# A change to a kernel

A Trainium2 kernel in raw Bass. Each change is traced through the code before it is run; then its result is given, and at the end why.

## The inputs

The reference program's inputs, by name, type and shape:

~~~text
x: float32 [4, 128, 512]
ctx_768: float32 [4, 2048, 384]
mask_BxS_bf1: bool [4, 128]
mask_BxS2_bf1: bool [4, 2048]
L0_xattn_Wq: float32 [512, 128]
L0_xattn_Wk: float32 [384, 128]
L0_xattn_Wv: float32 [384, 512]
L0_xattn_W_film_in: float32 [512, 1024]
L0_xattn_b_film_in: float32 [1024]
L0_xattn_W_film_out: float32 [512, 1024]
L0_xattn_b_film_out: float32 [1024]
L0_xattn_g_norm_in: float32 [512]
L0_xattn_b_norm_in: float32 [512]
L0_xattn_g_norm_out: float32 [512]
L0_xattn_b_norm_out: float32 [512]
L0_xattn_g_ffn: float32 [512]
L0_xattn_b_ffn: float32 [512]
L0_xattn_W1: float32 [512, 2048]
L0_xattn_b1: float32 [2048]
L0_xattn_W2: float32 [2048, 512]
L0_xattn_b2: float32 [512]
L0_xattn_log_dt: float32 [512]
L0_xattn_A_re: float32 [512, 64]
L0_xattn_A_im: float32 [512, 64]
L0_xattn_C_re: float32 [512, 64]
L0_xattn_C_im: float32 [512, 64]
L0_xattn_D_skip: float32 [512]
L0_xattn_mod_gate: float32 []
L0_attn_Wq: float32 [512, 512]
L0_attn_Wk: float32 [512, 512]
L0_attn_Wv: float32 [512, 512]
L0_attn_Wo: float32 [512, 512]
L0_ffn_gate_w: float32 [16, 512]
L0_ffn_w1: float32 [16, 512, 1024]
L0_ffn_w2: float32 [16, 1024, 512]
~~~

## The kernel

This version passes the check below. Parts that the changes do not touch are left out, as marked.

~~~python
import math
from contextlib import ExitStack
import numpy as np
import concourse.bass as bass
from concourse import mybir
P = 128
B, T, D = 4, 128, 512
G, DV = 2048, 384
XH, DH = 4, 32
TOPK = 32
NCH = 32
NST = 64
# ... lines 13 to 15 left out
KD = D // P
KV = DV // P
GC, GT = G // 512, G // P
NT = B * XH
LA, LB = 8, 16
# ... lines 21 to 35 left out
NPH, NSC = NT // 2, 5
# ... lines 37 to 48 left out
def shape_constants():
# ... lines 50 to 74 left out
    put("diag", (q[:, None] // LA % 4 == np.arange(4)[None, :]).astype(float))
# ... lines 76 to 87 left out
def build(nc, I, out, xrows, yrows, kdram):
# ... lines 89 to 91 left out
    with ctx:
# ... lines 93 to 98 left out
        S_ = Sems()
        X = sb("X", [P, B, D])
        XT = sb("XT", [P, B, D])
# ... lines 102 to 104 left out
        KA = sb("KA", [P, D])
        KP = sb("KP", [P, D])
        KB = sb("KB", [P, D])
        WQ = sb("WQ", [P, KD, P])
        WK = sb("WK", [P, KV, P])
        CCT = sb("CCT", [P, KV, B * T])
# ... lines 111 to 129 left out
        MG = sb("MG", [P, 1])
        DSK = sb("DSK", [P, KD])
        B1 = sb("B1", [P, HID // P])
        GFF = sb("GFF", [P, KD])
        BFF = sb("BFF", [P, KD])
        MV2 = sb("MV2", [P, B, 2])
        VE2 = sb("VE2", [P, B])
        RS2 = sb("RS2", [P, B])
        NB2 = sb("NB2", [P, B])
# ... lines 139 to 164 left out
        def at(off, *shape):
# ... lines 166 to 170 left out
            elif len(shape) == 3:
# ... lines 172 to 174 left out
        CXT = [at(6144, KV, 512), at(7680, KV, 512), at(0, KV, 512), at(1536, KV, 512)]
# ... lines 176 to 182 left out
        SA = [at(31744 + 512 * n, D) for n in range(4)] + [CCT[:, n, :] for n in range(3)] \
# ... lines 184 to 186 left out
        PM = at(31744, P, LA)
        PW = at(32768, P, LA)
        AL, UT, A1, A2 = (at(33792 + 512 * n, D) for n in range(4))
        ZA = at(35840, P, LA)
        MA = at(36864, P, LA)
        KRAW = QT[:, :].rearrange("p (a b) -> p a b", b=P)
        KTD, DTE, RDEN = KA, KA, KP
# ... lines 194 to 197 left out
        WV = at(11264, KV, D)
        WFI = [at(6144 + 2 * D * k, 2 * D) for k in range(KD)]
        WFO = [at(o, 2 * D) for o in (19456, 20480, 13312, 14336)]
        G_IN, B_IN = at(10240, D), at(10752, D)
        BFI, BFO = at(29696, 2, D), at(30720, 2, D)
        CTT, XL = at(15360, KD, B * T), at(17408, B, D)
# ... lines 204 to 220 left out
        H, HTL = CCT[:, 0:2, :].rearrange("p a b -> p (a b)"), CCT[:, 2, :]
# ... lines 222 to 224 left out
        Y = [XT[:, 0, :], XT[:, 1, :]]
        OWM, OWT = XT[:, 2, :], [XT[:, 3, :], KA[:, :]]
# ... lines 227 to 233 left out
        PS = ctx.enter_context(nc.psum_tensor("PS", [P, 8, 512], fp32))
        block = ctx.enter_context(nc.Block())
        class Chain:
            def __init__(self, eng, name):
                self.eng, self.sem, self.n = eng, S_[name], 0
            def __call__(self, ins):
                self.n += 1
                ins.then_inc(self.sem, 1)
                self.eng.wait_ge(self.sem, self.n)
        @block.sync
        def _(eng):
            def load(dst, src, sem):
                eng.dma_start(dst, src).then_inc(S_[sem], 16)
# ... lines 247 to 261 left out
            load(MU8[:, :].rearrange("p g -> p g"),
                 I["mask_ctx"].unsqueeze(0).broadcast_to([P // B, B, G]), "ld_mask")
# ... lines 264 to 273 left out
            load(MG[:, :], I["mod_gate"].partition_broadcast(P), "ld_small")
# ... lines 275 to 280 left out
            eng.dma_start(xrows[0:NSLOT, :].rearrange("(c p) d -> p c d", p=P),
                          ZRO.unsqueeze(1).broadcast_to([P, NXC, D])).then_inc(S_["st_zero"], 16)
# ... lines 283 to 296 left out
            eng.wait_ge(S_["s_ps"], GC * (NPH - 2))
            for k in range(KD):
                load(WFI[k], I["W_film_in"][k * P:(k + 1) * P, :], "ld_wfi")
            load(G_IN, I["g_in"].partition_broadcast(P), "ld_vin")
            load(B_IN, I["b_in"].partition_broadcast(P), "ld_vin")
            eng.wait_ge(S_["s_ps"], GC * NPH)
            load(WV[:, :, :], I["Wv"].rearrange("(k p) n -> p k n", p=P), "ld_wv")
# ... lines 304 to 308 left out
            eng.wait_ge(S_["masked"], NT - 2)
            for k in range(2):
                load(WFO[k], I["W_film_out"][k * P:(k + 1) * P, :], "ld_wfo")
            eng.wait_ge(S_["masked"], NT)
            for k in range(2, KD):
                load(WFO[k], I["W_film_out"][k * P:(k + 1) * P, :], "ld_wfo")
# ... lines 315 to 323 left out
            eng.wait_ge(S_["ct_ps"], KD + 1)
# ... lines 325 to 362 left out
        def _(eng):
# ... lines 364 to 367 left out
            def add_head(i):
# ... lines 369 to 371 left out
                eng.wait_ge(S_["masked"], i + 1)
# ... lines 373 to 391 left out
            def magnitudes(q):
                eng.wait_ge(S_["trig"], 2 * q + 1)
                eng.tensor_tensor(PM, ZA, MA, ALU.mult).then_inc(S_["pm"], 1)
                eng.wait_ge(S_["pm"], q + 1)
                for lo, hi in ((0, NST), (NST, 0)):
                    eng.dma_start(PW[hi:hi + NST], PM[lo:lo + NST]).then_inc(S_["swap"], 16)
# ... lines 398 to 401 left out
            def powers(q):
                eng.wait_ge(S_["swap"], 32 * (q + 1))
                a1, a2 = (v[:, q * P:(q + 1) * P].unsqueeze(2).broadcast_to([P, P, LA]) for v in (A1, A2))
                link(eng.tensor_tensor(PM, PM, a1, ALU.mult))
                link(eng.tensor_tensor(PW, PW, a2, ALU.mult))
                eng.tensor_tensor(PM, PM, PW, ALU.subtract).then_inc(S_["powers"], 1)
            def gains(b):
                eng.wait_ge(S_["xn"], b + 1)
                link(eng.tensor_tensor(XL[:, b, :], XL[:, b, :], G_IN, ALU.mult))
                eng.tensor_tensor(XL[:, b, :], XL[:, b, :], B_IN, ALU.add).then_inc(S_["xlg"], 1)
            def ratios():
                are, aim, cr, ci = (ABC[:, n, :] for n in range(4))
                tt, ts = eng.tensor_tensor, eng.tensor_scalar
                mul, add, sub = ALU.mult, ALU.add, ALU.subtract
# ... lines 416 to 423 left out
                link(tt(SA[1], SA[1], cr, sub))
                link(tt(SA[1], SA[1], RDEN[:, :], mul))
            def coefficients():
                tt, ts = eng.tensor_tensor, eng.tensor_scalar
                mul, add, sub = ALU.mult, ALU.add, ALU.subtract
# ... lines 429 to 439 left out
                link(tt(SA[2], SA[2], SA[4], sub))
                link(ts(A1, SA[2], c("sign"), 1.0, mul, mul))
                link(tt(SA[2], SA[0], SA[3], mul))
                link(tt(SA[4], SA[1], SA[6], mul))
                tt(A2, SA[2], SA[4], add).then_inc(S_["coef"], 1)
# ... lines 445 to 451 left out
            eng.wait_ge(S_["var"], 3)
            eng.tensor_tensor(RS2[:, :], VE2[:, :], c("mhalf"), ALU.pow).then_inc(S_["rstd"], 1)
            eng.wait_ge(S_["ld_mask"], 16)
            eng.tensor_scalar(MROW[:, :], MU8[:, :], -MASKED, MASKED, ALU.mult, ALU.add).then_inc(S_["mask_row"], 1)
            ratios()
            fractions(0)
            coefficients()
            for i in range(2, NT + 2):
                q, k = divmod(i, 4)
                if k == 0 and 1 <= q < 4:
                    powers(q - 1)
                add_head(i - 2)
                if k == 2 and 1 <= q < 4:
# ... lines 465 to 471 stand in the diff
                gains(b)
            eng.wait_ge(S_["gate"], 4)
            for b in range(B):
                eng.tensor_tensor(XT[:, b, :], XT[:, b, :], BFO[:, 1, :], ALU.add).then_inc(S_["xtb"], 1)
            eng.wait_ge(S_["ld_far"], 16)
            eng.tensor_scalar(IDB[:, :], ident, 1.0, None, ALU.mult).then_inc(S_["maskb"], 1)
            eng.tensor_scalar(CMB[:, :], c("causal"), 1.0, None, ALU.mult).then_inc(S_["maskb"], 1)
            eng.tensor_scalar(TRIB[:, :], c("tri"), 1.0, None, ALU.mult).then_inc(S_["maskb"], 1)
            for b in range(B):
                rstd(4 + b, b, b + 1)
            for b in range(B):
                rstd(8 + 2 * b, b, b + 1)
                rstd(9 + 2 * b, b, b + 1)
# ... lines 485 to 488 left out
            for b in range(B):
                for k in range(2):
                    eng.indirect_dma_start(xrows, bass.IndirectOffsetOnAxis(ap=SCU[:, b, k:k + 1], axis=0),
                                           XL[:, b, :], None).then_inc(S_["st_x"], 16)
# ... lines 493 to 501 left out
        def _(eng):
            link = Chain(eng, "act_chain")
            def columns(b, bank, ps, done):
                eng.wait_ge(S_[ps], b + 1)
                eng.activation(TT[:, :, b * T:(b + 1) * T], PS[:, bank, :].rearrange("p (a b) -> p a b", b=T),
                               ACT.Copy).then_inc(S_[done], 1)
            def context_keys(b, chunks):
                for k in chunks:
                    n = GC * b + k
                    eng.wait_ge(S_["kt_ps"], n + 1)
                    if k == 0 and b >= 2:
                        eng.wait_ge(S_["s_ps"], 2 * GC * (b - 1))
                    eng.activation(KT[b % 2][:, k * 512:(k + 1) * 512], PS[:, 4 + n % 2, :], ACT.Copy)\
                       .then_inc(S_["kt_sb"], 1)
            def scores(m, chunks):
                for k in chunks:
                    n = GC * m + k
                    eng.wait_ge(S_["s_ps"], n + 1)
                    for j in range(2):
                        i = 2 * m + j
                        if k == 0 and i >= NSC:
                            eng.wait_ge(S_["masked"], i - NSC + 1)
                        eng.activation(SC[i % NSC][:, k * 512:(k + 1) * 512], PS[:, 2 * (k % 2) + j, :], ACT.Copy)\
                           .then_inc(S_["s_sb"], 1)
            def exponentials(m):
                eng.wait_ge(S_["topk"], m + 1)
                pair = [(i, V32[:, i % 4, :], SM[:, i % 4, :]) for i in (2 * m, 2 * m + 1)]
                for i, v, a in pair:
                    link(eng.activation(a[:, 0:1], v[:, 0:1], ACT.Copy, scale=-SCALE))
                for i, v, a in pair:
                    link(eng.activation(EV[:, :], v, ACT.Exp, bias=a[:, 0:1], scale=SCALE, accum_out=a[:, 1:2]))
                for i, v, a in pair:
                    link(eng.activation(a[:, 2:3], a[:, 1:2], ACT.Ln, scale=float(XH)))
                for i, v, a in pair:
                    link(eng.activation(a[:, 3:4], a[:, 2:3], ACT.Identity, bias=a[:, 0:1], scale=-1.0))
                for i, v, a in pair:
                    if i >= 2:
                        eng.wait_ge(S_["added"], sums_until(i - 2))
                    eng.activation(W[i % 2], SC[i % NSC], ACT.Exp, bias=a[:, 3:4], scale=SCALE)\
                       .then_inc(S_["e_done"], 1)
            def attended_rows(b, part):
                for k in part:
                    eng.wait_ge(S_["at_ps"], 4 * b + k + 1)
                    if b and k == 0:
                        eng.wait_ge(S_["cc_ps"], b)
                    eng.activation(AT[:, 4 * k:4 * k + 4, :], PS[:, 5 + k % 2, :]
                                   .rearrange("p (a b) -> p a b", b=P), ACT.Copy).then_inc(S_["at_sb"], 1)
            def attended(b):
                eng.wait_ge(S_["cc_ps"], b + 1)
                eng.activation(CC[:, :], PS[:, 6, 0:DV], ACT.Copy, scale=TM[:, b:b + 1]).then_inc(S_["cc_sb"], 1)
                eng.wait_ge(S_["cct_ps"], b + 1)
                eng.activation(CCT[:, :, b * T:(b + 1) * T], PS[:, 6, 0:DV].rearrange("p (a b) -> p a b", b=P),
                               ACT.Copy).then_inc(S_["cct_sb"], 1)
# ... lines 555 to 577 stand in the diff
            def text_columns(b, bank):
                eng.wait_ge(S_["tr_ps"], b + 1)
                eng.activation(TT[:, :, b * T:(b + 1) * T], PS[:, bank, :].rearrange("p (a b) -> p a b", b=T),
                               ACT.Copy).then_inc(S_["tr_sb"], 1)
            eng.wait_ge(S_["ld_x"], 16)
            eng.dma_start(DTE[:, :], I["log_dt"].partition_broadcast(P)).then_inc(S_["ld_dt"], 16)
            for n, a in ((1, "A_im"), (0, "A_re")):
                for half in (0, NST):
                    eng.dma_start(ABC[half:half + NST, n, :], I[a]).then_inc(S_["ld_a"], 16)
            eng.wait_ge(S_["ld_dt"], 16)
            eng.activation(DTE[:, :], DTE[:, :], ACT.Exp).then_inc(S_["dt"], 1)
            context_keys(0, range(1))
            text_columns(0, 0)
            context_keys(0, range(1, 2))
            eng.wait_ge(S_["q_ps"], 1)
            eng.activation(QT[:, 0:T], PS[:, 6, 0:T], ACT.Copy).then_inc(S_["q_sb"], 1)
            eng.wait_ge(S_["ut"], 1)
            lag_turns(0)
            context_keys(0, range(2, 3))
            scores(0, range(2))
            eng.wait_ge(S_["phase"], 1)
            eng.activation(SA[4], AL, ACT.Tanh, scale=0.5).then_inc(S_["s4"], 1)
            eng.activation(SA[5], AL, ACT.Exp).then_inc(S_["s4"], 1)
            context_keys(0, range(3, 4))
            scores(0, range(2, 4))
            step_turns(0)
            eng.activation(SA[2], SA[2], ACT.Sin, scale=TWO_PI).then_inc(S_["s4"], 1)
            eng.activation(SA[3], SA[3], ACT.Sin, scale=TWO_PI).then_inc(S_["s4"], 1)
            eng.preload_act_table_set("natural_log_exp_and_others")
            for m in range(NPH + 1):
                q, late = divmod(m, 2)
                if 2 <= m:
                    exponentials(m - 1)
                if late:
                    if m + 1 < NPH:
                        scores(m + 1, (0, 1))
                    if q:
                        attended_rows(q - 1, (0, 1))
                    if m + 1 < NPH:
# ... lines 617 to 672 stand in the diff
                    last = eng.activation(TT[:, k, b * T:(b + 1) * T], PS[:, 5, k * P:(k + 1) * P], ACT.Identity,
                                          bias=BFF[:, k:k + 1], scale=GFF[:, k:k + 1])
                last.then_inc(S_["th_sb"], 1)
            for b in range(B):
                ffn_columns(b)
            eng.wait_ge(S_["x3"], B)
            for f in range(HID // P):
                eng.wait_ge(S_["f1_ps"], f + 1)
                eng.activation(GEL[:, f, :], PS[:, f % 8, :], ACT.Gelu, bias=B1[:, f:f + 1])\
                   .then_inc(S_["gelu"], 1)
            for b in range(3):
                columns(b, 4 + b % 2, "ta_ps", "ta_sb")
            def projected(n):
                a, u = PROJ[n]
                dst = {"q": QA, "k": KS, "v": VA}[a]
                eng.wait_ge(S_["qkv_ps"], n + 1)
                eng.activation(dst[:, u, :], PS[:, PROJ_BANK[n], :], ACT.Copy).then_inc(S_["qkv_sb"], 1)
            def exponents(u):
                for j in range(4):
                    eng.wait_ge(S_["a_shift"], 4 * u + j + 1)
                    eng.activation(PB[:, j, :], PB[:, j, :], ACT.Exp, scale=SCALE).then_inc(S_["a_exp"], 1)
            def row_reciprocals(u):
# ... lines 695 to 698 left out
                eng.activation(ARC, ARC, ACT.Exp, scale=-1.0).then_inc(S_["a_rec"], 1)
            def weights(u, part):
                for j in part:
# ... lines 702 to 704 left out
                    eng.activation(PBT[:, j, :], PS[:, 4 + j % 2, :], ACT.Copy).then_inc(S_["pt_sb"], 1)
# ... lines 706 to 733 left out
            for j in range(2):
                eng.wait_ge(S_["first_ps"], j + 1)
                eng.activation(XET[:, 2 * j:2 * j + 2, 0:FIRST], PS[:, j, 0:2 * FIRST]
                               .rearrange("p (a b) -> p a b", b=FIRST), ACT.Copy).then_inc(S_["first_sb"], 1)
# ... lines 738 to 745 left out
            for m in range(NPAIR):
# ... lines 747 to 752 left out
                eng.activation(yt, PS[:, 2, 0:256], ACT.Copy).then_inc(S_["y_sb"], 1)
# ... lines 754 to 762 left out
                eng.activation(y, PS[:, m % 2, :], ACT.Copy).then_inc(S_["y_sb"], 1)
# ... lines 764 to 769 left out
        def _(eng):
# ... lines 771 to 779 left out
            def normal(src, b, n, gain=None, bias=None, done=None):
                eng.wait_ge(S_["rstd"], n)
                last = eng.tensor_scalar(XL[:, b, :], src[:, b, :], MV[:, b, 0:1], RS[:, b:b + 1],
                                         ALU.subtract, ALU.mult)
                if gain is not None:
                    link(last)
                    link(eng.tensor_tensor(XL[:, b, :], XL[:, b, :], gain, ALU.mult))
                    last = eng.tensor_tensor(XL[:, b, :], XL[:, b, :], bias, ALU.add)
# ... lines 788 to 841 left out
            def masked(i):
                eng.wait_ge(S_["e_done"], i + 1)
                eng.scalar_tensor_tensor(out=W[i % 2], in0=SC[i % NSC], in1=W[i % 2],
                                         scalar=V32[:, i % 4, TOPK - 1:TOPK],
                                         op0=ALU.is_ge, op1=ALU.mult).then_inc(S_["masked"], 1)
# ... lines 847 to 850 left out
            def diagonal(q):
                eng.wait_ge(S_["g_ps"], q + 1)
                m = c("diag").unsqueeze(1).broadcast_to([P, P, 4])
                link(eng.tensor_tensor(GD.rearrange("p (a b) -> p a b", b=4),
                                       PS[:, 7, :].rearrange("p (a b) -> p a b", b=4), m, ALU.mult))
                eng.reduce_sum(RD[:, GRPS * q:GRPS * (q + 1), :],
                               GD.rearrange("p (a b c) -> p a b c", b=LB, c=4), AX.X).then_inc(S_["diag"], 1)
# ... lines 858 to 865 left out
            for b in range(B):
                eng.wait_ge(S_["rstd"], min(b, 1) + first)
                eng.tensor_scalar(XT[:, b, :], X[:, b, :], MV[:, b, 0:1], RS[:, b:b + 1],
                                  ALU.subtract, ALU.mult).then_inc(S_["xt"], 1)
            count[0] += 1
            for b in range(B):
                eng.wait_ge(S_["xt"], b + 1)
                link(eng.bn_stats(out=BN[:, b, :], in_=XT[:, b, :]))
# ... lines 874 to 880 left out
            mul, add, sub = ALU.mult, ALU.add, ALU.subtract
            link(tt(UT, DTE[:, :], aim, mul))
            ts(UT, UT, 1.0 / (2 * math.pi), None, mul).then_inc(S_["ut"], 1)
            link(tt(AL, DTE[:, :], are, mul))
            eng.wait_ge(S_["ut"], 1)
            link(ts(SA[0], UT, 0.5, None, mul))
            link(ts(SA[1], SA[0], ROUND, -ROUND, add, add))
            link(tt(SA[2], SA[0], SA[1], sub))
            link(ts(SA[1], UT, ROUND, -ROUND, add, add))
            tt(SA[3], UT, SA[1], sub).then_inc(S_["phase"], 1)
            link(tt(RDEN[:, :], are, are, mul))
            link(tt(SA[6], aim, aim, mul))
            link(tt(RDEN[:, :], RDEN[:, :], SA[6], add))
            link(ts(RDEN[:, :], RDEN[:, :], 0.5, None, mul))
            eng.reciprocal(RDEN[:, :], RDEN[:, :]).then_inc(S_["rden"], 1)
# ... lines 896 to 901 stand in the diff
                if i < NT:
                    chunk_maxima(i)
                if i == 1:
# ... lines 905 to 910 stand in the diff
                    diagonal(q - 1)
                if i < NT:
                    threshold(i)
                if i % 2 and i < NT:
                    settle(i // 2)
# ... lines 916 to 937 stand in the diff
            for b in range(B):
                eng.wait_ge(S_["xf_ps"], b + 1)
                link(tt(U[0], PS[:, 2, :], KA[:, :], mul))
                link(tt(U[1], PS[:, 3, :], KB[:, :], mul))
                link(tt(U[0], U[0], U[1], sub))
                link(tt(U[2], PS[:, 2, :], KB[:, :], mul))
                link(tt(U[3], PS[:, 3, :], KP[:, :], mul))
                tt(U[2], U[2], U[3], add).then_inc(S_["yf"], 1)
                if b:
                    normal(XT, b - 1, 3 + b, done="xl")
                if b + 1 < B:
                    modulate(b + 1)
                eng.wait_ge(S_["fo_ps"], b + 1)
# ... lines 951 to 955 left out
                tt(XT[:, b, :], XT[:, b, :], U[1], add).then_inc(S_["x3"], 1)
                eng.wait_ge(S_["x3"], b + 1)
                stats(XT, b)
            normal(XT, 3, 7, done="xl")
            eng.wait_ge(S_["ld_vec"], 16 * len(VECS))
            for b in range(B):
                link(tt(XT[:, b, :], XT[:, b, :], VEC["b2"], add))
            for b in range(B):
                eng.wait_ge(S_["f2_ps"], b + 1)
                tt(XT[:, b, :], XT[:, b, :], PS[:, b, :], add).then_inc(S_["f2_sb"], 1)
                eng.wait_ge(S_["f2_sb"], b + 1)
                normal(XT, b, stats(XT, b), VEC["g_out"], VEC["b_out"])
                link(tt(X[:, b, :], X[:, b, :], XL[:, b, :], add))
                normal(X, b, stats(X, b), done="xl")
            def shift(u):
                for j in range(4):
# ... lines 972 to 977 left out
                    tt(PB[:, j, :].rearrange("p (a b) -> p a b", b=T), s,
                       WM[:, j, :].unsqueeze(2).broadcast_to([P, B, T]), sub).then_inc(S_["a_shift"], 1)
# ... lines 980 to 993 left out
            for b in range(B):
# ... lines 995 to 997 left out
                if b >= 2:
# ... lines 999 to 1001 left out
                    for k in range(2):
                        link(tt(OH[:, r, k, :], c("expert").unsqueeze(1).broadcast_to([P, n, E]),
                                I8F[:, r, k:k + 1].broadcast_to([P, n, E]), ALU.is_equal))
# ... lines 1005 to 1009 left out
            for x, lo, w in ((0, 0, CAP), (1, CAP, CAP), (2, 2 * CAP, TAIL)):
                tt(OHF[:, :, lo:lo + w], c("slot")[:, 1:w + 1].unsqueeze(1).broadcast_to([P, B, w]),
                   RT[:, :, x:x + 1].broadcast_to([P, B, w]), ALU.is_equal).then_inc(S_["ohf"], 1)
# ... lines 1013 to 1019 left out
            link(eng.scalar_tensor_tensor(out=SC2[:, :, :], in0=SL[:, :, :], scalar=-1.0, in1=spare, op0=add, op1=sub))
# ... lines 1021 to 1028 left out
            link(tt(WT2[:, :, :], V8[:, :, 0:2], WS[:, :, 0:1].broadcast_to([P, B, 2]), mul))
            link(tt(WT2[:, :, :], WT2[:, :, :], OKW[:, :, :], mul))
            for x in range(2):
# ... lines 1032 to 1034 left out
                link(tt(WT2[:, :, :], WT2[:, :, :], LW[:, :, :], sub))
# ... lines 1036 to 1071 left out
        def _(eng):
            mm = eng.matmul
            def tr(dst, src, rows=P, **kw):
                return eng.transpose(dst, src, c("ident", rows)[:, 0:rows])
            def text_columns(b, bank):
                eng.wait_ge(S_["xt"], b + 1)
                for k in range(KD):
                    last = tr(PS[:, bank, k * P:(k + 1) * P], XT[:, b, k * P:(k + 1) * P])
                last.then_inc(S_["tr_ps"], 1)
            def queries(lo, hi):
                eng.wait_ge(S_["tr_sb"], hi)
                for k in range(KD):
                    last = mm(PS[:, 6, lo * T:hi * T], WQ[:, k, :], TT[:, k, lo * T:hi * T],
                              start=k == 0, stop=k == KD - 1)
                last.then_inc(S_["q_ps"], 1)
            def columns(b, bank, xl, done):
                eng.wait_ge(S_["xl"], xl + b + 1)
                for k in range(KD):
                    last = tr(PS[:, bank, k * P:(k + 1) * P], XL[:, b, k * P:(k + 1) * P])
                last.then_inc(S_[done], 1)
            def context_keys(b, chunks):
                for k in chunks:
                    n = GC * b + k
                    slot = n if n < 4 else n % 2
                    eng.wait_ge(S_[f"ld_cxt{slot}"], 16 * (n // 2 if n >= 4 else 1) if slot < 2 else 16)
                    if n >= 2:
                        eng.wait_ge(S_["kt_sb"], n - 1)
                    for j in range(KV):
                        last = mm(PS[:, 4 + n % 2, :], WK[:, j, :], CXT[slot][:, j, :],
                                  start=j == 0, stop=j == KV - 1)
                    last.then_inc(S_["kt_ps"], 1)
            def scores(m, chunks):
                b = m // 2
                t = slice(b * T, (b + 1) * T)
                eng.wait_ge(S_["q_sb"], 1 + min(b, 1))
                for k in chunks:
                    n, cols = GC * m + k, slice(k * 512, k * 512 + 512)
                    eng.wait_ge(S_["kt_sb"], GC * b + k + 1)
                    if n >= 2:
                        eng.wait_ge(S_["s_sb"], 2 * (n - 1))
                    for j in range(2):
                        h = 2 * (m % 2) + j
                        r = slice(DH * h, DH * h + DH)
                        mm(PS[:, 2 * (k % 2) + j, :], QT[r, t], KT[b % 2][r, cols], start=True, stop=False)
                    for j in range(2):
                        h = 2 * (m % 2) + j
                        r = slice(DH * h, DH * h + B)
                        last = mm(PS[:, 2 * (k % 2) + j, :], SELB[r, b:b + 1].broadcast_to([B, P]), MROW[r, cols], start=False, stop=True)
                    last.then_inc(S_["s_ps"], 1)
            def attended_rows(b, part):
                eng.wait_ge(S_["added"], 3 * (b + 1))
                eng.wait_ge(S_["kt_sb"], GC * min(b + 3, B))
                eng.wait_ge(S_["cct_sb"], b)
                for k in part:
                    if k >= 2:
                        eng.wait_ge(S_["at_sb"], 4 * b + k - 1)
                    for g in range(4):
                        n = 4 * k + g
                        last = tr(PS[:, 5 + k % 2, g * P:(g + 1) * P], DS[:, n * P:(n + 1) * P])
                    last.then_inc(S_["at_ps"], 1)
            def context_rows(b):
                eng.wait_ge(S_["at_sb"], 4 * (b + 1))
                for g in range(GT):
                    if g % 4 == 0:
                        eng.wait_ge(S_[f"ld_ctx{g // 4}"], 16 * (b + 1))
                    last = mm(PS[:, 6, 0:DV], AT[:, g, :], CTX[:, g, :], start=g == 0, stop=g == GT - 1)
                last.then_inc(S_["cc_ps"], 1)
            def attended(b):
                eng.wait_ge(S_["cc_sb"], b + 1)
                for k in range(KV):
                    last = tr(PS[:, 6, k * P:(k + 1) * P], CC[:, k * P:(k + 1) * P])
                last.then_inc(S_["cct_ps"], 1)
            def lags(q):
                eng.wait_ge(S_["powers"], q + 1)
                eng.wait_ge(S_["steps"], q + 1)
                if q:
                    eng.wait_ge(S_["diag"], q)
                for g in range(GRPS):
                    for j in range(4):
                        d = slice(16 * g + 4 * j, 16 * g + 4 * j + 4)
                        last = mm(PS[32 * j:32 * j + 32, 7, 64 * g:64 * g + 64],
                                  PM[:, d, :].rearrange("p m a -> p (m a)"), ZT[:, :, d], start=True, stop=True)
                last.then_inc(S_["g_ps"], 1)
            eng.wait_ge(S_["ld_wk"], 16)
            context_keys(0, range(1))
            eng.wait_ge(S_["ld_c"], 16)
            text_columns(0, 0)
            context_keys(0, range(1, 2))
            eng.wait_ge(S_["ld_w"], 16)
            queries(0, 1)
            context_keys(0, range(2, 3))
            eng.wait_ge(S_["selb"], 1)
            eng.wait_ge(S_["mask_row"], 1)
            scores(0, range(2))
            context_keys(0, range(3, 4))
            scores(0, range(2, 4))
            for m in range(NPH + 1):
                q, late = divmod(m, 2)
                if late:
                    if m + 1 < NPH:
                        scores(m + 1, (0, 1))
                    if q:
                        attended_rows(q - 1, (0, 1))
                    if m + 1 < NPH:
                        scores(m + 1, (2, 3))
                    if q:
                        attended_rows(q - 1, (2, 3))
                        context_rows(q - 1)
                else:
# ... lines 1181 to 1186 stand in the diff
                        eng.wait_ge(S_["kt_sb"], 2 * GC)
                        for b in range(1, B):
                            if b == 3:
                                eng.wait_ge(S_["tr_sb"], 2)
                            text_columns(b, (5, 7)[b % 2])
# ... lines 1192 to 1213 stand in the diff
                for n, m in enumerate(("fxa", "fxb")):
                    last = mm(PS[:, 2 + n, :], c(m), XL[:, b, :], start=True, stop=True)
                last.then_inc(S_["xf_ps"], 1)
            def inverse(b):
                eng.wait_ge(S_["yf"], b + 1)
                eng.wait_ge(S_["x3"], b)
                mm(PS[:, 4, :], c("ga"), U[0], start=True, stop=False)
                mm(PS[:, 4, :], c("gb"), U[2], start=False, stop=True).then_inc(S_["y_ps"], 1)
            eng.wait_ge(S_["ld_wv"], 16)
            eng.wait_ge(S_["cct_sb"], 3)
            eng.wait_ge(S_["s_sb"], 2 * GC * NPH)
            for k in range(KD):
                for j in range(KV):
                    last = mm(PS[:, k, 0:3 * T], WV[:, j, k * P:(k + 1) * P], CCT[:, j, 0:3 * T],
                              start=j == 0, stop=j == KV - 1)
# ... lines 1229 to 1256 stand in the diff
            for b in range(1, B):
                transform(b)
                if b + 1 < B:
                    film_in(b + 1)
                film_out(b)
# ... lines 1262 to 1267 stand in the diff
                    last = mm(PS[:, f % 8, lo * T:hi * T], W1[:, k, f * P:(f + 1) * P], TT[:, k, lo * T:hi * T],
                              start=k == 0, stop=k == KD - 1)
                return last
            eng.wait_ge(S_["th_sb"], 3)
            eng.wait_ge(S_["yf"], B)
            eng.wait_ge(S_["ld_w1"], 16)
            for f in range(2):
                up(f, 0, 3)
            columns(3, 5, 0, "th_ps")
            eng.wait_ge(S_["x3"], B)
            eng.wait_ge(S_["th_sb"], B)
            for f in range(HID // P):
                if f >= 8:
                    eng.wait_ge(S_["gelu"], f - 7)
# ... lines 1282 to 1284 left out
            for b in range(B):
                for f in range(HID // P):
                    last = mm(PS[:, b, :], GEL[:, f, b * T:(b + 1) * T], W2[:, f, :], start=f == 0, stop=f == HID // P - 1)
# ... lines 1288 to 1292 left out
            def project(n):
# ... lines 1294 to 1296 left out
                for k in range(KD):
                    if a == "v":
                        last = mm(PS[:, PROJ_BANK[n], :], TT[:, k, u * P:(u + 1) * P], WTR[:, 2, k, :],
                                  start=k == 0, stop=k == KD - 1)
                    else:
                        last = mm(PS[:, PROJ_BANK[n], :], WTR[:, "qk".index(a), k, u * P:(u + 1) * P], TT[:, k, :],
# ... lines 1303 to 1314 left out
            def block_scores(u):
                eng.wait_ge(S_["qkv_sb"], 5 if u == 0 else 6 + 2 * u)
                for j in range(4):
                    if u:
                        eng.wait_ge(S_["a_shift"], 4 * u - 3 + j)
                    mm(PS[:, j, :].rearrange("p (a b) -> p a b", b=T), IDB[:, :],
                       CMB[:, :].unsqueeze(1).broadcast_to([P, B, T]), start=True, stop=False)
                for b in range(B):
                    t = slice(b * T, (b + 1) * T)
                    for j in range(4):
                        r = slice(DH * j, DH * j + DH)
                        last = mm(PS[:, j, t], QA[r, u, t], KS[r, u, t], start=False, stop=b == B - 1)
                        if b == B - 1:
                            last.then_inc(S_["as_ps"], 1)
            def block_transposes(u, part):
                for j in part:
# ... lines 1331 to 1337 left out
            def output(b, ks):
# ... lines 1339 to 1341 left out
                for k in ks:
                    last = mm(PS[:, b, :], AO[:, k, t], WTR[:, 3, k, :], start=k == 0, stop=k == KD - 1)
                if ks[-1] == KD - 1:
                    last.then_inc(S_["o_ps"], 1)
            def block_values(u):
# ... lines 1347 to 1350 left out
                for b in range(B):
                    t = slice(b * T, (b + 1) * T)
                    for j in range(4):
                        r, h = slice(DH * j, DH * j + DH), 4 * u + j
                        mm(PS[r, 6, t], VA[:, b, DH * h:DH * h + DH], PBT[:, j, t], start=True, stop=True)
                for j in range(4):
                    r = slice(DH * j, DH * j + DH)
                    last = mm(PS[r, 7, :], c("ones")[:, 0:DH], PBT[:, j, :], start=True, stop=True)
# ... lines 1359 to 1388 left out
            def gate(b):
                eng.wait_ge(S_["tm_sb"], b + 1)
                for k in range(KD):
                    last = mm(PS[:, 6 + b // 3, b % 3 * E:(b % 3 + 1) * E], TT[:, k, b * T:(b + 1) * T], GWT[:, k, :],
# ... lines 1393 to 1402 left out
            for b in range(B):
                for j in range(b + 1):
                    last = mm(PS[:, 6, b * E:(b + 1) * E], TRIB[:, :] if j == b else ONEB[:, :], PICK[:, j, :],
# ... lines 1406 to 1414 left out
            def pair_up(m):
# ... lines 1416 to 1422 left out
                for j in range(2):
                    for k in range(KD):
                        for q in range(4):
                            x, at_ = q // 2, a + CAP * (q // 2) + 32 * (q % 2)
                            mm(PS[32 * q:32 * q + 32, 4 + j, :], XET[:, k, at_:at_ + 32],
                               w[:, x, k, 512 * j:512 * j + 512], start=k == 0, stop=k == KD - 1)
                for k in range(KD):
                    for q in range(4):
                        x, j, at_ = q // 2, q % 2, a + CAP * (q // 2) + ROWS
                        last = mm(PS[32 * q:32 * q + 32, 6, :], XET[:, k, at_:at_ + 32],
                                  w[:, x, k, 512 * j:512 * j + 512], start=k == 0, stop=k == KD - 1)
                last.then_inc(S_["m1_ps"], 1)
            def pair_down(m):
# ... lines 1436 to 1440 left out
                for f in range(F // P):
                    for q in range(4):
                        x, n = q // 2, q % 2
                        at_ = ROWS * x + 32 * (f // 4)
                        last = mm(PS[32 * q:32 * q + 32, 2, 0:256], HTT[:, f % 4, at_:at_ + 32],
                                  w[:, x, f, 256 * n:256 * n + 256], start=f == 0, stop=f == F // P - 1)
                last.then_inc(S_["mt_ps"], 1)
                for f in range(F // P):
                    for q in range(4):
                        last = mm(PS[32 * q:32 * q + 32, m % 2, :], HT[:, f, 32 * q:32 * q + 32], w[:, q // 2, f, :],
# ... lines 1451 to 1453 left out
            for j in range(2):
                for x in range(2):
                    k = 2 * j + x
                    for b in range(B):
                        last = mm(PS[:, j, x * FIRST:(x + 1) * FIRST], XL[:, b, k * P:(k + 1) * P], OHF[:, b, :],
# ... lines 1459 to 1482 left out
            bank = (4, 5, 3, 7)
            eng.wait_ge(S_["y_sb"], 2 * NPAIR - 1)
            for b in range(B):
                for n in range(2):
                    mm(PS[:, bank[b], 256 * n:256 * n + 256], OWT[n][:, b * T:(b + 1) * T], YT[(NPAIR - 1) % 2],
                       start=n == 0, stop=False)
            eng.wait_ge(S_["y_sb"], 2 * NPAIR)
            for b in range(B):
                mm(PS[:, bank[b], :], OWM[:, b * T:(b + 1) * T], Y[(NPAIR - 1) % 2], start=False, stop=True)\
# ... lines 1492 to 1502 left out
def kernel(**inputs):
# ... lines 1504 to 1529 left out
    kdram = nc.dram_tensor("s4d_kernel", (D, LA * LB), _mybir.dt.float32, kind="Internal").ap()
# ... lines 1531 to 1533 left out
~~~

## The check

Each version is built for the chip and then run in the instruction-level simulator with its race detector on. The run must end, and the outputs must be finite and agree with the reference within bounds. A version can fail by a data race, a semaphore race, a deadlock, NaN or inf, wrong values, a read of memory that it has not written, or a refusal by the build. The simulator fills memory that was never written with NaN and refuses most reads of bytes that still belong to an earlier tile.

## Change 1, to the kernel above

~~~diff
--- before.py
+++ after.py
@@ -465,7 +465,7 @@
                     fractions(q)
                 if k == 3 and q < 4:
                     magnitudes(q)
-                if i == NT - 1:
+                if i == NT:
                     eng.wait_ge(S_["ld_vin"], 32)
                     gains(0)
             for b in range(1, B):
@@ -555,23 +555,28 @@
             def lag_turns(q):
                 ut = UT[:, q * P:(q + 1) * P]
                 if q:
-                    eng.wait_ge(S_["g_ps"], q)
+                    eng.wait_ge(S_["pm"], q)
                 for k in range(LA):
                     eng.activation(ZA[:, :, k], ut, ACT.Identity, bias=c("off1"), scale=float(LB * k))
             def step_turns(q):
                 ut = UT[:, q * P:(q + 1) * P]
+                if q:
+                    eng.wait_ge(S_["g_ps"], q)
                 for k in range(LB):
                     last = eng.activation(ZT[:, k, :], ut, ACT.Identity, bias=c("off1"), scale=float(k))
                 last.then_inc(S_["turn"], 1)
-            def powers(q):
-                al = AL[:, q * P:(q + 1) * P]
+            def sines(q):
                 eng.wait_ge(S_["frac"], 2 * q + 2)
                 link(eng.activation(ZA, ZA, ACT.Sin, scale=TWO_PI))
                 link(eng.activation(ZT, ZT, ACT.Sin, scale=TWO_PI))
                 eng.preload_act_table_set("natural_log_exp_and_others")
+            def lag_sizes(q):
+                al = AL[:, q * P:(q + 1) * P]
                 for k in range(LA):
                     last = eng.activation(MA[:, :, k], al, ACT.Exp, scale=float(LB * k))
                 last.then_inc(S_["trig"], 1)
+            def step_sizes(q):
+                al = AL[:, q * P:(q + 1) * P]
                 for k in range(LB):
                     last = eng.activation(MGN[:, k, :], al, ACT.Exp, scale=float(k))
                 last.then_inc(S_["trig"], 1)
@@ -617,56 +622,63 @@
                         scores(m + 1, (2, 3))
                     if q:
                         attended_rows(q - 1, (2, 3))
-                    if q < 4:
-                        powers(q)
+                    if q:
+                        sines(q)
+                    lag_sizes(q)
+                    if q:
+                        step_sizes(q)
                     if q == 3:
                         attended(2)
-                        eng.wait_ge(S_["nb"], 1)
-                        eng.wait_ge(S_["masked"], NT - 3)
-                        for b in range(B):
-                            eng.activation(XL[:, b, :], XT[:, b, :], ACT.Identity, bias=NB2[:, b:b + 1],
-                                           scale=RS2[:, b:b + 1]).then_inc(S_["xn"], 1)
-                else:
-                    for part in ((0, 1), (2, 3)):
-                        if m + 1 < NPH:
-                            scores(m + 1, part)
-                        if m == 0 and part[0]:
-                            exponentials(0)
-                        if q + 1 < B:
-                            context_keys(q + 1, part)
+                elif m < NPH:
+                    if m == 2:
+                        step_sizes(0)
+                    scores(m + 1, (0, 1))
+                    if q + 1 < B:
+                        context_keys(q + 1, (0, 1))
+                    scores(m + 1, (2, 3))
+                    if q:
+                        lag_turns(q)
+                        step_turns(q)
+                    else:
+                        exponentials(0)
+                    if q + 1 < B:
+                        context_keys(q + 1, (2, 3))
                     if m == 0:
                         for b in range(1, B):
                             text_columns(b, (5, 7)[b % 2])
+                        sines(0)
                         eng.wait_ge(S_["q_ps"], 2)
                         eng.activation(QT[:, T:B * T], PS[:, 6, T:B * T], ACT.Copy).then_inc(S_["q_sb"], 1)
                     if m == 2:
                         eng.wait_ge(S_["ld_small"], 16 * 7)
                         link(eng.activation(TM[:, :], TM8[:, :], ACT.Copy))
-                    if 2 <= q < 4:
+                    if q >= 2:
                         attended(q - 2)
-                    if 1 <= q < 4:
-                        lag_turns(q)
-                        step_turns(q)
             eng.wait_ge(S_["masked"], NT - 4)
             for k in range(KD):
                 eng.wait_ge(S_["ct_ps"], k + 1)
                 eng.activation(CTT[:, k, 0:3 * T], PS[:, k, 0:3 * T], ACT.Copy, scale=MG[:, 0:1])\
                    .then_inc(S_["ct_sb"], 1)
+            eng.wait_ge(S_["nb"], 1)
+            eng.wait_ge(S_["masked"], NT - 3)
+            for b in range(B):
+                eng.activation(XL[:, b, :], XT[:, b, :], ACT.Identity, bias=NB2[:, b:b + 1],
+                               scale=RS2[:, b:b + 1]).then_inc(S_["xn"], 1)
             eng.wait_ge(S_["ld_bf"], 32)
             for v in (BFI, BFO):
                 eng.activation(v[:, 0, :], v[:, 0, :], ACT.Identity, bias=c("one"), scale=MG[:, 0:1])\
                    .then_inc(S_["gate"], 1)
                 eng.activation(v[:, 1, :], v[:, 1, :], ACT.Copy, scale=MG[:, 0:1]).then_inc(S_["gate"], 1)
+            eng.wait_ge(S_["kt2_ps"], 1)
+            eng.activation(KTD[:, :], PS[:, 5, :], ACT.Copy).then_inc(S_["ktd"], 1)
             attended_rows(3, range(4))
             attended(3)
-            eng.wait_ge(S_["kt2_ps"], 1)
-            eng.activation(KTD[:, :], PS[:, 5, :], ACT.Copy).then_inc(S_["ktd"], 1)
-            eng.wait_ge(S_["ct_ps"], KD + 1)
-            eng.activation(CTT[:, :, 3 * T:B * T], PS[:, 0, :].rearrange("p (a b) -> p a b", b=T),
-                           ACT.Copy, scale=MG[:, 0:1]).then_inc(S_["ct_sb"], 1)
             eng.wait_ge(S_["spec_ps"], 1)
             for dst, bank in ((KA, 4), (KP, 5), (KB, 7)):
                 eng.activation(dst[:, :], PS[:, bank, :], ACT.Copy).then_inc(S_["spec"], 1)
+            eng.wait_ge(S_["ct_ps"], KD + 1)
+            eng.activation(CTT[:, :, 3 * T:B * T], PS[:, 5, :].rearrange("p (a b) -> p a b", b=T),
+                           ACT.Copy, scale=MG[:, 0:1]).then_inc(S_["ct_sb"], 1)
             def ffn_columns(b):
                 eng.wait_ge(S_["th_ps"], b + 1)
                 for k in range(KD):
@@ -896,6 +908,12 @@
             eng.wait_ge(S_["rstd"], 3)
             eng.scalar_tensor_tensor(out=NB2[:, :], in0=MV2[:, :, 0], scalar=-1.0, in1=RS2[:, :], op0=mul, op1=mul)\
                .then_inc(S_["nb"], 1)
+            def last_powers():
+                eng.wait_ge(S_["swap"], 32 * 4)
+                a1, a2 = (v[:, 3 * P:4 * P].unsqueeze(2).broadcast_to([P, P, LA]) for v in (A1, A2))
+                link(tt(PM, PM, a1, mul))
+                link(tt(PW, PW, a2, mul))
+                tt(PM, PM, PW, sub).then_inc(S_["powers"], 1)
             link(eng.memset(FT[:, :], 0.0))
             for i in range(NT + 2):
                 q, k = divmod(i, 4)
@@ -905,6 +923,8 @@
                     whole(0)
                 if k == 2 and 1 <= q < 4:
                     whole(q)
+                if i == NT:
+                    last_powers()
                 if 2 <= i < NT + 2:
                     masked(i - 2)
                 if k == 3 and q:
@@ -916,22 +936,15 @@
             def modulate(b):
                 xl = XL[:, b, :]
                 eng.wait_ge(S_["xlg"], b + 1)
-                eng.wait_ge(S_["fi_ps"], b + 1)
+                eng.wait_ge(S_["fi_ps"], 2 * b + 1)
                 link(tt(US, PS[:, 0, :], BFI[:, 0, :], add))
                 link(tt(xl, xl, US, mul))
+                eng.wait_ge(S_["fi_ps"], 2 * b + 2)
                 link(tt(xl, PS[:, 1, :], xl, add))
                 tt(xl, xl, BFI[:, 1, :], add).then_inc(S_["x2"], 1)
-            def last_powers():
-                eng.wait_ge(S_["swap"], 32 * 4)
-                a1, a2 = (v[:, 3 * P:4 * P].unsqueeze(2).broadcast_to([P, P, LA]) for v in (A1, A2))
-                link(tt(PM, PM, a1, mul))
-                link(tt(PW, PW, a2, mul))
-                tt(PM, PM, PW, sub).then_inc(S_["powers"], 1)
-            last_powers()
-            eng.wait_ge(S_["powers"], 4)
+            diagonal(3)
             eng.wait_ge(S_["gate"], 4)
             modulate(0)
-            diagonal(3)
             eng.wait_ge(S_["ld_k"], 16)
             tt(KRAW[:, :, 0], KRAW[:, :, 0], DSK[:, :], add).then_inc(S_["kraw"], 1)
             eng.wait_ge(S_["spec"], 3)
@@ -1181,6 +1194,8 @@
                     for part in ((0, 1), (2, 3)):
                         if m + 1 < NPH:
                             scores(m + 1, part)
+                        if part[0] and 1 <= q < 4:
+                            lags(q - 1)
                         if q + 1 < B:
                             context_keys(q + 1, part)
                     if m == 0:
@@ -1192,22 +1207,22 @@
                         queries(1, B)
                     if q >= 2:
                         attended(q - 2)
-                    if 1 <= q < 4:
-                        lags(q - 1)
-            def film(b, w, bank, sem):
+            def film(b, w, bank, sem, halves):
                 for j in range(2):
                     for k in range(KD):
                         last = mm(PS[:, bank + j, :], CTT[:, k, b * T:(b + 1) * T], w[k][:, j * D:(j + 1) * D],
                                   start=k == 0, stop=k == KD - 1)
-                last.then_inc(S_[sem], 1)
+                    if j or halves:
+                        last.then_inc(S_[sem], 1)
             def film_in(b):
                 if b:
                     eng.wait_ge(S_["x2"], b)
-                eng.wait_ge(S_["ct_sb"], KD if b < 1 else KD + 1)
-                film(b, WFI, 0, "fi_ps")
+                eng.wait_ge(S_["ct_sb"], KD if b < 3 else KD + 1)
+                film(b, WFI, 0, "fi_ps", True)
             def film_out(b):
+                eng.wait_ge(S_["ct_sb"], KD if b < 3 else KD + 1)
                 eng.wait_ge(S_["x3"], b)
-                film(b, WFO, 6, "fo_ps")
+                film(b, WFO, 6, "fo_ps", False)
             def transform(b):
                 eng.wait_ge(S_["x2"], b + 1)
                 eng.wait_ge(S_["yf"], b)
@@ -1229,28 +1244,28 @@
                 last.then_inc(S_["ct_ps"], 1)
             eng.wait_ge(S_["ld_far"], 16)
             eng.wait_ge(S_["ld_wfi"], 16 * KD)
+            lags(3)
             film_in(0)
-            lags(3)
             transform(0)
-            attended_rows(3, range(4))
-            context_rows(3)
-            attended(3)
             eng.wait_ge(S_["kraw"], 1)
             for k in range(KD):
                 last = tr(PS[:, 5, k * P:(k + 1) * P], KRAW[:, k, :])
             last.then_inc(S_["kt2_ps"], 1)
-            eng.wait_ge(S_["cct_sb"], B)
-            for k in range(KD):
-                for j in range(KV):
-                    last = mm(PS[:, 0, k * T:(k + 1) * T], WV[:, j, k * P:(k + 1) * P], CCT[:, j, 3 * T:B * T],
-                              start=j == 0, stop=j == KV - 1)
-            last.then_inc(S_["ct_ps"], 1)
             eng.wait_ge(S_["ktd"], 1)
+            attended_rows(3, range(4))
+            context_rows(3)
             for m, bank in (("fxa", 4), ("fkp", 5), ("fkb", 7)):
                 last = mm(PS[:, bank, :], c(m), KTD[:, :], start=True, stop=True)
             last.then_inc(S_["spec_ps"], 1)
+            attended(3)
             film_in(1)
+            eng.wait_ge(S_["cct_sb"], B)
             eng.wait_ge(S_["spec"], 3)
+            for k in range(KD):
+                for j in range(KV):
+                    last = mm(PS[:, 5, k * T:(k + 1) * T], WV[:, j, k * P:(k + 1) * P], CCT[:, j, 3 * T:B * T],
+                              start=j == 0, stop=j == KV - 1)
+            last.then_inc(S_["ct_ps"], 1)
             eng.wait_ge(S_["ld_wfo"], 16 * KD)
             film_out(0)
             inverse(0)
@@ -1262,6 +1277,8 @@
                 inverse(b)
                 if b >= 2:
                     eng.wait_ge(S_["th_sb"], b - 1)
+                else:
+                    eng.wait_ge(S_["ct_sb"], KD + 1)
                 columns(b - 1, 5, 0, "th_ps")
             def up(f, lo, hi):
                 for k in range(KD):
~~~

### Trace

1. Hunks in order.
- Pool: `gains(0)` moves from i=15 to i=16.
- ACT: `lag_turns` waits on `pm`; `step_turns` takes the `g_ps` wait; `powers` splits into `sines`, `lag_sizes`, `step_sizes` (ZA, ZT, MA, MGN, `trig`).
- ACT loop: those calls are reordered, and the XL normalisation moves behind the CTT copies. KTD now precedes `attended_rows(3)`; the last CTT copy moves behind `spec` and reads bank 5.
- DVE: `last_powers` moves to i=16; `modulate` waits on `fi_ps` twice; `diagonal(3)` precedes `modulate(0)`; the wait on `powers` 4 goes.
- PE: `lags` sits between score and key chunks; `film` can increment per half; `ct_sb` thresholds change; the tail is reordered; `columns(0, 5, ...)` gains a `ct_sb` wait.

2. Pool, i=16. Can `gains(0)` block something that `xn` needs? ACT raises `xn` after `exponentials(7)`, four `ct_ps`, `nb` and `masked` 13. `exponentials(7)` needs sums through head 13, from `add_head(13)` at i=15. `masked(12)` runs on DVE at i=14. Nothing there needs Pool past i=16. `add_head(15)` at i=17 feeds `attended_rows(3)`. Closed.

3. ZA under the weaker wait. `lag_turns(1)` overwrites ZA after `pm` 1. The printed consumer is `eng.tensor_tensor(PM, ZA, MA, ALU.mult).then_inc(S_["pm"], 1)`, so its read has completed. MA is rewritten by `lag_sizes(1)` later on ACT, behind the same wait.

4. Does PM lose its protection from PE? `magnitudes(1)` writes PM after `trig` 3. ACT raises `trig` 3 at m=3, after `step_turns(1)` at m=2 waited for `g_ps` 1, the end of `lags(0)`. PW is covered too: `lags(0)` waited for `powers` 1, Pool's last read of PW. ZT is covered directly by the new wait, and MGN by `g_ps` through `steps`. The `steps` producer is left out.

5. `trig` counts: m=1 `lag_sizes(0)` gives 1; m=2 `step_sizes(0)` gives 2; m=3 gives 3 and 4; m=7 gives 7 and 8. All increments are on ACT, which the Trainium skill's TensorE page calls strict FIFO. `magnitudes(q)` waits for 2q+1, matching.

6. Does `sines(0)` at m=0 stall? It needs `frac` 2. Pool's `fractions(0)` runs before its loop; DVE's `whole(0)` comes at i=1, after scores already copied. Neither needs ACT beyond m=0. PE's transposes and `queries(1, B)` do not depend on the sines. Closed.

7. Deadlock at m=2. ACT: `exponentials(1)`, `step_sizes(0)`, scores, keys (0,1), scores, `lag_turns(1)`, `step_turns(1)`, keys (2,3). PE: scores, keys (0,1), scores, `lags(0)`, keys (2,3). `lags(0)` needs `powers` 1, from Pool i=4, after `magnitudes(0)` at i=3 with `trig` already issued. `exponentials(1)` needs sums through head 1, which `add_head(1)` gives before `magnitudes(0)`. The orders match.

8. Middle trip m=4: `lags(1)` needs `diag` 1 from DVE at i=7, whose scores come from ACT at m=2 and `masked(5)` from `exponentials(2)` at m=3. `powers(1)` is Pool i=8, with `trig` 3 and 4 from m=3. SC slots for heads 10 and 11 need `masked` 6 and 7; head 6 is in `exponentials(3)`, before them. At m=6, `lags(2)` needs `powers` 3 (Pool i=12) and `diag` 2 (DVE i=11). Both are reachable.

9. `last_powers` at DVE i=16 waits for `swap` 128. Pool issues those DMAs at i=15, after `add_head(13)`, which needs `masked(13)` at DVE i=15. No cycle. `lags(3)` waits `powers` 4; DVE then meets `g_ps` 4 in `diagonal(3)`, so the removed wait on `powers` is implied before later reuse of PM. `tt`, `mul`, `sub` are already in use above it.

10. PSUM at the tail. Bank 7: spec follows `kraw`, which follows `diagonal(3)` and its linked read. Bank 5: KRAW transposes follow `at_sb` 12 from `context_rows(2)`; `attended_rows(3)` follows `ktd`; spec follows `at_sb` 16; the last ct product follows `spec` 3; `columns(0, 5)` follows `ct_sb` 5. Bank 4: `inverse(0)` follows `spec` 3. Bank 6: `film_out(0)` follows `cct_sb` 4. KTD aliases KA, but ACT rewrites KA only after `spec_ps`.

11. Tail deadlock: ACT goes gate, KTD, rows(3), CC, CCT, spec copies, ct copy. PE goes transform(0), kt2, rows(3), context, spec, attended(3), film_in(1), ct. ACT's `cct_ps` 4 wait is met by PE after the spec products, with no dependence on the spec copies. Gate precedes `x2` 1 on both sides. Closed.

12. `fi_ps` halves: b=0 waits 1 and 2, b=3 waits 7 and 8, against 8 increments. DVE reads bank 0 while PE writes bank 1: different banks. `film_in(1)` still waits for `x2` 1. Any other `fi_ps` waiter would be among left-out lines.

13. `ct_sb` 4 suffices for b below 3, since the first copies fill columns 0:3T. b=3 waits for 5, in both film calls.

14. Formerly `spec` 3 implied the second ct product was done. Now DVE may write U[0] while PE still reads CCT and WV. U's address is left out. US was already written while they were live, which says nothing of U. The printed lines show no overlap. The sync wait on `ct_ps` KD+1 merely fires later; the `kraw` and context loads that PE needs were needed before that point in the old order as well, and the film loads sit earlier on the sync queue.

15. XL: the moved writes keep `masked` 13 and `nb`; Pool's XT update still follows `xn` through all `gains`.

16. No printed line leads to a failure. The riskiest new access is `lag_turns` overwriting ZA and, through it, the PM rewrite; `eng.wait_ge(S_["pm"], q)` and the `g_ps` wait in `step_turns` close it. The residual risk is left-out aliasing of U and left-out `fi_ps` waits. The forecast is a pass.

Verdict before the run: it passes the check (chance of passing: 77 in 100).

### Result

The version passed the check. It also gave the right result on a Trainium2 chip.

## Why change 1 passed

A near version failed with a data race:

~~~text
PsumBankConflict: PSUM bank conflict (core 0): PE WRITE(PS) and the earlier Activation READ(PS) both use PSUM bank 5, partitions 0-31, and nothing orders them: the earlier instruction is Activation instruction #418 and engine PE is only synchronized with Activation instructions through #417.
Prior Instruction I-1151 : ACT Activation wait:S[ct_ps]>=5 out=[dt.float32@AR_set+15744:[[37888, 128], [512, 4], [1, 128]]] in=[dt.float32@PS_set+2560:[[4096, 128], [1, 512]], 0, dt.float32@MG_set:[[1, 128], [1, 1]], 0] func=ActivationFunctionType.Copy  update:S[ct_sb]++1
[cut]
~~~

From that version to this one:

~~~diff
--- before.py
+++ after.py
@@ -1278,4 +1278,6 @@
                 if b >= 2:
                     eng.wait_ge(S_["th_sb"], b - 1)
+                else:
+                    eng.wait_ge(S_["ct_sb"], KD + 1)
                 columns(b - 1, 5, 0, "th_ps")
             def up(f, lo, hi):
~~~

It could most easily have broken at PSUM bank 5 in the tail. The old code put the last context product in bank 0, and `film_in(1)` waited for `ct_sb` `KD + 1`. The change moves the product and ACT's copy to `PS[:, 5, :]`, and relaxes `film_in` to `KD if b < 3`; `film_out`, which had no `ct_sb` wait of its own, gets the same one. PE then reaches `columns(b - 1, 5, 0, "th_ps")` at b=1 with no inherited wait on that copy.

The added `else: eng.wait_ge(S_["ct_sb"], KD + 1)` supplies it. KD is 4, so PE waits for the fifth `ct_sb` increment, which the copy makes on completion.

The near version lacks only those two lines. Its message names ACT's `Copy` waiting on `S[ct_ps]>=5`, reading `PS_set+2560` (5 × 512, bank 5) and raising `S[ct_sb]`. PE is ordered only through #417, and the copy is #418. The PE writer's instruction is not printed in the message; in the code, PE's first write of bank 5 after that product is the transposes of `columns(0, 5, ...)`.

The deciding rule, stated by the message and by the Trainium skill's PSUM page, is that two engines on the same bank and quadrant need an order between them. For b=2 and b=3 the `th_sb` waits follow the copy in ACT's FIFO.

The trace in hindsight. The forecast was right. Step 10 decided it: "`columns(0, 5)` follows `ct_sb` 5" is exactly the order that the near version loses. Step 13 also found that b below 3 needs only `ct_sb` 4, which is why no earlier film call supplies that order. 

Step 14 rested on left-out lines, the address of U and the sync loads; step 12 left possible other `fi_ps` waiters open, and steps 4 and 7 rely on a `steps` producer that is not printed. The pass, in the simulator and on the chip, settles these for this version. Step 16 ranked ZA and PM as the riskiest access, while the near run shows bank 5 to be the tighter place.

To carry over. When a change moves a product to another PSUM bank and also relaxes the waits that used to follow its evacuation, find the next writer of the new bank on every loop trip, and check that something orders it after the evacuating copy, such as a wait on the copy's own increment or on that of a later compute instruction of that engine.
